# A change to a kernel

A Trainium2 kernel in Tile for eight cores. Each change is traced through the code before it is run; then its result is given, and at the end why.

## The inputs

From the reference program:

~~~python
kernel_name = 'mk_adaln_ffn_d1_seqx_r4_6d815f'
~~~

The reference program's inputs, by name, type and shape, before any split over the cores:

~~~text
x: bfloat16 [64, 64, 256]
cond_512: bfloat16 [64, 128]
L0_cond_down_project: bfloat16 [256, 64]
L0_cond_down_gamma: bfloat16 [128, 64]
L0_cond_down_beta: bfloat16 [128, 64]
L0_cond_up_project: bfloat16 [64, 256]
L0_cond_up_gamma: bfloat16 [128, 256]
L0_cond_up_beta: bfloat16 [128, 256]
L0_ffn_attn_norm_w: bfloat16 [256]
L0_ffn_ffn_norm_w: bfloat16 [256]
L0_ffn_qkv_w: bfloat16 [256, 1536]
L0_ffn_qkv_b: bfloat16 [1536]
L0_ffn_proj_w: bfloat16 [1024, 256]
L0_ffn_proj_b: bfloat16 [256]
L0_ffn_attn_sink: bfloat16 [16]
L0_ffn_gate_w: bfloat16 [256, 32]
L0_ffn_gate_b: bfloat16 [32]
L0_ffn_W_up: bfloat16 [32, 256, 512]
L0_ffn_W_down: bfloat16 [32, 256, 256]
~~~

## The kernel

This version passes the check below.

~~~python
import numpy as np
import concourse.bass as bass
from concourse import mybir
from concourse.kernels.custom_comms.mesh import tile_mesh_allgather_device
BF = mybir.dt.bfloat16
F16 = mybir.dt.float16
F32 = mybir.dt.float32
AF = mybir.ActivationFunctionType
ALU = mybir.AluOpType
AX = mybir.AxisListType
def input_shard_spec():
    ax = ("core_a", "core_b", "hbm")
    return {"x": (ax, None, None), "cond_512": (ax, None)}
def const_tables():
    pos = np.arange(64, dtype=np.float32) / 32.0
    inv = (1.0 / 150000.0 ** (np.arange(0, 64, 2, dtype=np.float32) / 64.0)).astype(np.float32)
    f = inv[:, None] * pos[None, :]
    cos = np.repeat(np.cos(f), 2, axis=0)
    sin = np.repeat(np.sin(f), 2, axis=0)
    cos = np.concatenate([cos, cos], 0)
    sin = np.concatenate([sin, sin], 0)
    rope = np.stack([cos, sin, cos / 8, sin / 8, sin / 8, -cos / 8], 1)
    ident = np.eye(128, dtype=np.float32)
    q = np.arange(128) % 64
    mask = np.where(np.arange(64)[None, :] > q[:, None], -1e30, 0.0).astype(np.float32)
    return np.concatenate([ident, rope.reshape(128, 384), mask], 1).astype(np.float32)
def bc(ap, axis, n):
    a = ap.unsqueeze(axis)
    shp = list(a.shape)
    shp[axis] = n
    return a.to_broadcast(shp)
def kernel(tc, ins, outs):
    nc = tc.nc
    E = 32
    x, cond = ins["x"], ins["cond_512"]
    L = {k[3:]: v for k, v in ins.items() if k.startswith("L0_")}
    import contextlib
    with contextlib.ExitStack() as st:
        wp = st.enter_context(tc.sbuf_pool(name="wp", bufs=1))
        bp = st.enter_context(tc.sbuf_pool(name="bp", bufs=1))
        sp = st.enter_context(tc.sbuf_pool(name="sp", bufs=2))
        pp = st.enter_context(tc.psum_pool(name="pp", bufs=6))
        def bank(dt=F32, shape=(128, 512)):
            return pp.tile(list(shape), dt, name="bk")
        def W(shape, dt, name):
            return wp.tile(list(shape), dt, name=name)
        x_sb = W([128, 4, 256], BF, "x_sb")
        cond_sb = W([8, 128], BF, "cond_sb")
        ctab = W([128, 576], F32, "ctab")
        dgb = W([128, 2, 64], BF, "dgb")
        ugb = W([128, 2, 256], BF, "ugb")
        pd = W([128, 2, 64], BF, "pd")
        pu = W([128, 256], BF, "pu")
        wq = W([128, 2, 1536], BF, "wq")
        qbv = W([1, 256], BF, "qbv")
        wo = W([128, 8, 256], BF, "wo")
        sink = W([128, 8], BF, "sink")
        wg = W([128, 2, 32], BF, "wg")
        gb = W([1, 32], BF, "gb")
        wup = W([128, E, 2, 512], BF, "wup")
        wdn = W([128, E, 2, 256], BF, "wdn")
        tabs = nc.inline_tensor(const_tables(), name="ctabs")
        nc.sync.dma_start(out=cond_sb[:], in_=cond[:, :])
        nc.sync.dma_start(out=x_sb[:], in_=x[:, :, :].flatten().rearrange("(i p d) -> p i d", p=128, d=256))
        nc.scalar.dma_start(out=ctab[:], in_=tabs[:, :])
        nc.scalar.dma_start(out=dgb[:, 0, :], in_=L["cond_down_gamma"][:, :])
        nc.scalar.dma_start(out=dgb[:, 1, :], in_=L["cond_down_beta"][:, :])
        nc.sync.dma_start(out=pd[:], in_=L["cond_down_project"][:, :].rearrange("(k p) h -> p k h", p=128))
        nc.sync.dma_start(out=ugb[:, 0, :], in_=L["cond_up_gamma"][:, :])
        nc.sync.dma_start(out=ugb[:, 1, :], in_=L["cond_up_beta"][:, :])
        nc.sync.dma_start(out=pu[0:64, :], in_=L["cond_up_project"][:, :])
        nc.sync.dma_start(out=pu[64:128, :], in_=L["cond_up_project"][:, :])
        nc.sync.dma_start(out=wq[:], in_=L["ffn_qkv_w"][:, :].rearrange("(k p) n -> p k n", p=128))
        with nc.allow_non_contiguous_dma("small vectors"):
            qkvb = L["ffn_qkv_b"]
            for hh in range(2):
                nc.gpsimd.dma_start(
                    out=sink[hh * 64:hh * 64 + 64, :].rearrange("p (g r) -> p g r", g=2),
                    in_=L["ffn_attn_sink"][:].rearrange("(g h r) -> h g r", g=2, h=2)[hh].partition_broadcast(64))
        vr = W([34, 128], BF, "vr")
        nc.gpsimd.memset(vr[:], 0.0)
        for hh in range(2):
            for g in range(2):
                o = g * 512 + hh * 256
                nc.gpsimd.dma_start(out=vr[g * 4:g * 4 + 4, hh * 64:hh * 64 + 64], in_=qkvb[o:o + 256].rearrange("(r d) -> r d", r=4))
        kb2 = qkvb[1024:1280].rearrange("(c p) -> c p", p=128)
        nc.gpsimd.dma_start(out=vr[8:10, :], in_=kb2)
        nc.gpsimd.dma_start(out=vr[10:12, :], in_=L["ffn_attn_norm_w"][:].rearrange("(k p) -> k p", p=128))
        nc.gpsimd.dma_start(out=vr[12:14, :], in_=L["ffn_ffn_norm_w"][:].rearrange("(k p) -> k p", p=128))
        nc.gpsimd.dma_start(out=vr[14:16, :], in_=L["ffn_proj_b"][:].rearrange("(k p) -> k p", p=128))
        kraw = W([34, 128], BF, "kraw")
        nc.gpsimd.dma_start(out=kraw[32:34, :], in_=kb2)
        nc.gpsimd.dma_start(out=qbv[:], in_=qkvb[1280:1536].unsqueeze(0))
        nc.gpsimd.dma_start(out=gb[:], in_=L["ffn_gate_b"][:].unsqueeze(0))
        wov = L["ffn_proj_w"][:, :].rearrange("(g h r d) n -> h d g r n", g=2, h=2, r=4)
        for hh in range(2):
            for g in range(2):
                nc.sync.dma_start(out=wo[hh * 64:hh * 64 + 64, g * 4:g * 4 + 4, :], in_=wov[hh][:, g])
        nc.sync.dma_start(out=wg[:], in_=L["ffn_gate_w"][:, :].rearrange("(k p) n -> p k n", p=128))
        for e in range(0, E, 4):
            nc.sync.dma_start(out=wup[:, e:e + 4].rearrange("p e k n -> p (e k) n"),
                              in_=L["ffn_W_up"][e:e + 4].rearrange("e (k p) n -> p (e k) n", p=128))
            nc.sync.dma_start(out=wdn[:, e:e + 4].rearrange("p e k n -> p (e k) n"),
                              in_=L["ffn_W_down"][e:e + 4].rearrange("e (k p) n -> p (e k) n", p=128))
        idb = W([128, 128], BF, "idb")
        idh = W([128, 128], F16, "idh")
        rope = W([128, 6, 64], F16, "rope")
        maskt = W([128, 64], BF, "maskt")
        ones = W([128, 128], BF, "ones")
        nc.vector.tensor_copy(idb[:], ctab[:, 0:128])
        nc.gpsimd.tensor_copy(idh[:], ctab[:, 0:128])
        nc.gpsimd.tensor_copy(rope[:].rearrange("p a b -> p (a b)"), ctab[:, 128:512])
        nc.gpsimd.tensor_copy(maskt[:], ctab[:, 512:576])
        nc.vector.memset(ones[:], 1.0)
        wkr = W([128, 2, 256], BF, "wkr")
        for k in range(2):
            src = wq[:, k, 1024:1280].rearrange("p (j t) -> p t j", t=2)
            dst = wkr[:, k, :].rearrange("p (j t) -> p t j", t=2)
            nc.gpsimd.tensor_scalar(dst[:, 0], src[:, 1], -1.0, None, op0=ALU.mult)
            nc.gpsimd.tensor_copy(dst[:, 1], src[:, 0])
        wqp = W([128, 2, 8, 128], BF, "wqp")
        for k in range(2):
            for g in range(2):
                nc.vector.tensor_copy(wqp[:, k, g * 4:g * 4 + 4, :].rearrange("p r (h d) -> p r h d", h=2),
                                      wq[:, k, g * 512:g * 512 + 512].rearrange("p (h r d) -> p r h d", h=2, r=4))
        kv_, rv_ = [z[32:34, :].rearrange("p (j t) -> p t j", t=2) for z in (kraw, vr)]
        nc.gpsimd.tensor_scalar(rv_[:, 0], kv_[:, 1], -1.0, None, op0=ALU.mult)
        nc.gpsimd.tensor_copy(rv_[:, 1], kv_[:, 0])
        vec = W([128, 34], F32, "vec")
        t = bank(BF, (128, 1024))
        nc.tensor.transpose(t[:, 0:34], vr[:], idb[0:34, 0:34])
        nc.vector.tensor_copy(vec[:], t[:, 0:34])
        qbf = vec[:, 0:8]
        nwf = vec[:, 10:14].rearrange("p (a k) -> p a k", a=2)
        pbf = vec[:, 14:16]
        kbf = [vec[:, 8:10], vec[:, 32:34]]
        sinkf = W([128, 8], F32, "sinkf")
        nc.vector.tensor_copy(sinkf[:], sink[:])
        condT = W([128, 8], BF, "condT")
        t = bank(BF, (128, 1024))
        nc.tensor.transpose(t[:, 0:8], cond_sb[:], idb[0:8, 0:8])
        nc.vector.tensor_copy(condT[:], t[:, 0:8])
        xT = W([128, 2, 512], BF, "xT")
        t = bank(BF, (128, 1024))
        for k in range(2):
            for i in range(4):
                nc.tensor.transpose(t[:, k * 512 + i * 128:k * 512 + i * 128 + 128], x_sb[:, i, k * 128:k * 128 + 128], idb[:])
        nc.scalar.copy(xT[:].rearrange("p k t -> p (k t)"), t[:])
        cdx = W([128, 8, 64], BF, "cdx")
        nc.vector.tensor_copy(cdx[:], bc(condT[:], 2, 64))
        wd = W([128, 2, 8, 64], BF, "wd")
        dbb = W([128, 8, 64], BF, "dbb")
        for hb in range(2):
            t = bank()
            t4 = t[:].rearrange("p (b two h) -> p b two h", b=4, two=2)
            for b in range(4):
                bb = hb * 4 + b
                nc.tensor.matmul(t[:, b * 128:b * 128 + 128], condT[:, bb:bb + 1].to_broadcast([128, 128]),
                                 dgb[:].rearrange("p a h -> p (a h)"), start=True, stop=True)
            nc.vector.tensor_tensor(wd[:, :, hb * 4:hb * 4 + 4, :], bc(pd[:], 2, 4), bc(t4[:, :, 0, :], 1, 2), op=ALU.mult)
            nc.scalar.copy(dbb[:, hb * 4:hb * 4 + 4, :], t4[:, :, 1, :])
        wu = W([128, 4, 256], BF, "wu")
        ubb = W([128, 4, 256], BF, "ubb")
        for i in range(4):
            t = bank()
            nc.tensor.matmul(t[:], cdx[:, 2 * i:2 * i + 2, :].rearrange("p a h -> p (a h)"),
                             ugb[:].rearrange("p a h -> p (a h)"), start=True, stop=True)
            nc.vector.tensor_tensor(wu[:, i, :], pu[:], t[:, 0:256], op=ALU.mult)
            nc.scalar.copy(ubb[:, i, :], t[:, 256:512])
        act = W([128, 4, 64], BF, "act")
        t = bank()
        for i in range(4):
            for par in range(2):
                b = 2 * i + par
                o = t[par * 64:par * 64 + 64, i * 64:i * 64 + 64]
                for n, lhs in enumerate([wd[:, 0, b, :], wd[:, 1, b, :], dbb[:, b, :], dbb[:, b, :]]):
                    nc.tensor.matmul(o, lhs, xT[:, n % 2, b * 64:b * 64 + 64], start=(n == 0), stop=(n == 3))
        nc.scalar.activation(act[:].rearrange("p i t -> p (i t)"), t[:, 0:256], AF.Relu)
        h0 = bp.tile([128, 2, 512], F32, name="h0")
        for par in range(2):
            t = bank()
            t4 = t[:].rearrange("p (d i q) -> p d i q", d=2, i=4)
            ph = slice(par * 64, par * 64 + 64)
            for d in range(2):
                nc.tensor.matmul(t4[:, d], idb[:], xT[:, d, :].rearrange("p (i a q) -> p a i q", a=2, q=64)[:, par],
                                 start=(d == 0), stop=False, skip_group_check=True)
            for d in range(2):
                for i in range(4):
                    for lhs in (wu, ubb):
                        nc.tensor.matmul(t4[:, d, i, :], lhs[ph, i, d * 128:d * 128 + 128],
                                         act[ph, i, :], start=False, stop=True, skip_group_check=True)
            for d in range(2):
                nc.scalar.copy(h0[:, d, :].rearrange("p (i a q) -> p a i q", a=2, q=64)[:, par], t4[:, d])
        def rmsnorm(src, wsel, name):
            out = W([128, 2, 512], F16, name)
            sq = sp.tile([128, 2, 512], BF, name="c2")
            nc.scalar.activation(sq[:], src[:], AF.Square, scale=1.0 / 16)
            t = bank()
            for k in range(2):
                nc.tensor.matmul(t[:], ones[:], sq[:, k, :], start=(k == 0), stop=(k == 1))
            rs = sp.tile([128, 512], F32, name="d2")
            nc.vector.tensor_scalar(rs[:], t[:], 1e-5, None, op0=ALU.add)
            nc.scalar.activation(rs[:], rs[:], AF.Ln)
            nc.scalar.activation(rs[:], rs[:], AF.Exp, scale=-0.5)
            for k in range(2):
                nc.vector.scalar_tensor_tensor(out[:, k, :], src[:, k, :], nwf[:, wsel, k:k + 1], rs[:], op0=ALU.mult, op1=ALU.mult)
            return out
        hT = rmsnorm(h0, 0, "hT")
        v_sb = W([128, 4, 256], F16, "v_sb")
        for i in range(4):
            t = bank()
            for k in range(2):
                nc.tensor.matmul(t[:, 0:256], hT[:, k, i * 128:i * 128 + 128], wq[:, k, 1280:1536], start=(k == 0), stop=False)
            nc.tensor.matmul(t[:, 0:256], ones[0:1, :], qbv[:], start=False, stop=True)
            nc.scalar.copy(v_sb[:, i, :], t[:, 0:256])
        kr = W([128, 2, 2, 512], F16, "kr")
        for gp in range(2):
            ab = sp.tile([128, 2, 512], F16, name="a2")
            for w in range(2):
                t = bank()
                for k in range(2):
                    lhs = wq[:, k, 1024 + gp * 128:1024 + gp * 128 + 128] if w == 0 else wkr[:, k, gp * 128:gp * 128 + 128]
                    nc.tensor.matmul(t[:], lhs, hT[:, k, :], start=(k == 0), stop=(k == 1))
                nc.scalar.activation(ab[:, w, :], t[:], AF.Identity, bias=kbf[w][:, gp:gp + 1])
            for s in range(2):
                tt = sp.tile([128, 2, 512], F16, name="b2")
                nc.vector.tensor_tensor(tt[:].rearrange("p w (b t) -> p w b t", b=8), ab[:].rearrange("p w (b t) -> p w b t", b=8),
                                        bc(rope[:, 2 + 2 * s:4 + 2 * s, :], 2, 8), op=ALU.mult)
                nc.vector.tensor_tensor(kr[:, gp, s, :], tt[:, 0, :], tt[:, 1, :], op=ALU.add)
        qr = bp.tile([128, 8, 2, 512], F16, name="big")
        for c in range(8):
            gp, r = divmod(c, 4)
            t = bank()
            for k in range(2):
                nc.tensor.matmul(t[:], wqp[:, k, c, :], hT[:, k, :], start=(k == 0), stop=(k == 1))
            qa = sp.tile([128, 512], F16, name="e1")
            nc.scalar.activation(qa[:], t[:], AF.Identity, bias=qbf[:, c:c + 1])
            nc.vector.tensor_tensor(qr[:, c].rearrange("p s (b t) -> p s b t", b=8),
                                    bc(qa[:].rearrange("p (b t) -> p b t", b=8), 1, 2),
                                    bc(rope[:, 0:2, :], 2, 8), op=ALU.mult)
        yT = W([128, 8, 512], F16, "yT")
        for i in range(4):
            p2 = sp.tile([128, 8, 2, 64], F16, name="a2")
            for par in range(2):
                b = 2 * i + par
                S = bank()
                S3 = S[:].rearrange("p (c k) -> p c k", c=8)
                nc.tensor.matmul(S[:], idb[:], bc(maskt[:], 1, 8), start=True, stop=False, skip_group_check=True)
                for c in range(8):
                    for hh in range(2):
                        hs = slice(hh * 64, hh * 64 + 64)
                        for s in range(2):
                            nc.tensor.matmul(S3[hs, c, :], qr[hs, c, s, b * 64:b * 64 + 64], kr[hs, c // 4, s, b * 64:b * 64 + 64],
                                             start=False, stop=True, skip_group_check=True)
                mx = sp.tile([128, 8], F32, name="mx")
                nc.vector.tensor_reduce(mx[:], S3, axis=AX.X, op=ALU.max)
                nc.vector.tensor_tensor(mx[:], mx[:], sinkf[:], op=ALU.max)
                dd = sp.tile([128, 8, 64], F32, name="c2")
                nc.vector.tensor_tensor(dd[:], S3, bc(mx[:], 2, 64), op=ALU.subtract)
                pe = sp.tile([128, 8, 64], F16, name="e1")
                nc.scalar.activation(pe[:], dd[:], AF.Exp)
                es = sp.tile([128, 8], F32, name="es")
                nc.vector.tensor_tensor(es[:], sinkf[:], mx[:], op=ALU.subtract)
                nc.scalar.activation(es[:], es[:], AF.Exp)
                sm = sp.tile([128, 8], F32, name="sm")
                nc.vector.tensor_reduce(sm[:], pe[:], axis=AX.X, op=ALU.add)
                nc.vector.tensor_tensor(sm[:], sm[:], es[:], op=ALU.add)
                nc.vector.reciprocal(sm[:], sm[:])
                nc.gpsimd.tensor_tensor(p2[:, :, par, :], pe[:], bc(sm[:], 2, 64), op=ALU.mult)
            pT = sp.tile([128, 8, 128], F16, name="b2")
            t = bank(F16, (128, 1024))
            for c in range(8):
                nc.tensor.transpose(t[:, c * 128:c * 128 + 128], p2[:, c].rearrange("p a k -> p (a k)"), idh[:])
            nc.scalar.copy(pT[:].rearrange("p c t -> p (c t)"), t[:])
            for par in range(2):
                yp = bank()
                y4 = yp[:].rearrange("p (g r q) -> p g r q", g=2, r=4)
                ps = slice(par * 64, par * 64 + 64)
                for gp in range(2):
                    for hh in range(2):
                        nc.tensor.matmul(y4[hh * 64:hh * 64 + 64, gp], v_sb[ps, i, (2 * gp + hh) * 64:(2 * gp + hh) * 64 + 64],
                                         pT[ps, gp * 4:gp * 4 + 4, hh * 64:hh * 64 + 64], start=True, stop=True, skip_group_check=True)
                b = 2 * i + par
                nc.scalar.copy(yT[:, :, b * 64:b * 64 + 64], yp[:].rearrange("p (c q) -> p c q", c=8))
        x2 = W([128, 2, 512], F32, "x2")
        for d in range(2):
            t = bank()
            for c in range(8):
                nc.tensor.matmul(t[:], wo[:, c, d * 128:d * 128 + 128], yT[:, c, :], start=(c == 0), stop=(c == 7))
            nc.vector.scalar_tensor_tensor(x2[:, d, :], t[:], pbf[:, d:d + 1], h0[:, d, :], op0=ALU.add, op1=ALU.add)
        h2 = rmsnorm(x2, 1, "h2")
        xs = bp.tile([128, 2, 512], F32, name="h0")
        nc.gpsimd.tensor_tensor(xs[:], x2[:], xT[:], op=ALU.add)
        lg = bank()
        for i in range(4):
            for k in range(2):
                nc.tensor.matmul(lg[:, i * 32:i * 32 + 32], h2[:, k, i * 128:i * 128 + 128], wg[:, k, :], start=(k == 0), stop=False)
            nc.tensor.matmul(lg[:, i * 32:i * 32 + 32], ones[0:1, :], gb[:], start=False, stop=True)
        lg3 = lg[:, 0:128].rearrange("p (i e) -> p i e", i=4)
        m8 = W([128, 4, 8], F32, "m8")
        for i in range(4):
            nc.vector.max(m8[:, i, :], lg3[:, i, :])
        msk = W([128, 4, 32], F32, "msk")
        nc.vector.tensor_tensor(msk[:], lg3, bc(m8[:, :, 3], 2, 32), op=ALU.is_ge)
        gd = W([128, 4, 32], F32, "gd")
        nc.vector.tensor_tensor(gd[:], lg3, bc(m8[:, :, 0], 2, 32), op=ALU.subtract)
        nc.scalar.activation(gd[:], gd[:], AF.Exp)
        nc.vector.tensor_tensor(gd[:], gd[:], msk[:], op=ALU.mult)
        gs = W([128, 4], F32, "gs")
        nc.vector.tensor_reduce(gs[:], gd[:], axis=AX.X, op=ALU.add)
        nc.vector.reciprocal(gs[:], gs[:])
        cw = W([128, 4, 32], BF, "cw")
        nc.vector.tensor_tensor(cw[:], gd[:], bc(gs[:], 2, 32), op=ALU.mult)
        cT = W([128, 512], BF, "cT")
        nc.gpsimd.memset(cT[:], 0.0)
        t = bank(BF, (128, 1024))
        for i in range(4):
            nc.tensor.transpose(t[0:32, i * 128:i * 128 + 128], cw[:, i, :], idb[:])
        nc.vector.tensor_copy(cT[0:32, :], t[0:32, 0:512])
        ya = [pp.tile([128, 512], F32, name=f"ya{d}", bufs=1) for d in range(2)]
        for e in range(E):
            cb = bank()
            nc.tensor.matmul(cb[:], idb[:, e:e + 1].to_broadcast([128, 128]), cT[:], start=True, stop=True)
            cbs = sp.tile([128, 512], BF, name="e1")
            nc.scalar.copy(cbs[:], cb[:])
            hh_ = sp.tile([128, 2, 512], BF, name="d2")
            for f in range(2):
                pu_, pg_ = bank(), bank()
                for k in range(2):
                    nc.tensor.matmul(pu_[:], wup[:, e, k, f * 128:f * 128 + 128], h2[:, k, :], start=(k == 0), stop=(k == 1))
                for k in range(2):
                    nc.tensor.matmul(pg_[:], wup[:, e, k, 256 + f * 128:256 + f * 128 + 128], h2[:, k, :], start=(k == 0), stop=(k == 1))
                sg = sp.tile([128, 512], BF, name="sg")
                nc.scalar.activation(sg[:], pg_[:], AF.Silu)
                uc = sp.tile([128, 512], BF, name="uc")
                nc.vector.tensor_tensor(uc[:], pu_[:], cbs[:], op=ALU.mult)
                nc.vector.tensor_tensor(hh_[:, f, :], uc[:], sg[:], op=ALU.mult)
            for d in range(2):
                for f in range(2):
                    nc.tensor.matmul(ya[d][:], wdn[:, e, f, d * 128:d * 128 + 128], hh_[:, f, :],
                                     start=(e == 0 and f == 0), stop=(e == E - 1 and f == 1))
        oT = W([128, 2, 512], BF, "oT")
        for d in range(2):
            nc.vector.tensor_tensor(oT[:, d, :], ya[d][:], xs[:, d, :], op=ALU.add)
        ob = W([128, 4, 256], BF, "ob")
        t = bank(BF, (128, 1024))
        for i in range(4):
            for d in range(2):
                nc.tensor.transpose(t[:, i * 256 + d * 128:i * 256 + d * 128 + 128], oT[:, d, i * 128:i * 128 + 128], idb[:])
        nc.vector.tensor_copy(ob[:].rearrange("p i d -> p (i d)"), t[:])
        every = bp.tile([128, 8, 1024], BF, name="big")
        tile_mesh_allgather_device(tc, every[:], ob[:].rearrange("p i d -> p (i d)"), "R p f -> S p R f", replica_groups=[list(range(8))])
        nc.sync.dma_start(out=outs[0][:, :, :].flatten().rearrange("(r i p d) -> p r i d", r=8, i=4, p=128),
                          in_=every[:].rearrange("p r (i d) -> p r i d", i=4))
~~~

## The check

Each version is built for the chip and then run in the instruction-level simulator with its race detector on. The run must end, and the outputs must be finite and agree with the reference within bounds. A version can fail by a data race, a semaphore race, a deadlock, NaN or inf, wrong values, a read of memory that it has not written, or a refusal by the build. The simulator fills memory that was never written with NaN and refuses most reads of bytes that still belong to an earlier tile. Tile gives a tile its slot at its first write; tiles of one tag take their slots in the order in which the code first writes them, while other ready work may be reordered; a deadlock over slots is found when the kernel is built.

## Change 1, to the kernel above

~~~diff
--- before.py
+++ after.py
@@ -23,7 +23,10 @@
     ident = np.eye(128, dtype=np.float32)
     q = np.arange(128) % 64
     mask = np.where(np.arange(64)[None, :] > q[:, None], -1e30, 0.0).astype(np.float32)
-    return np.concatenate([ident, rope.reshape(128, 384), mask], 1).astype(np.float32)
+    tri = (np.arange(128)[:, None] < np.arange(32)[None, :]).astype(np.float32)
+    ev = np.arange(128, dtype=np.float32)[:, None]
+    iota = np.broadcast_to(np.arange(128, dtype=np.float32)[None, :], (128, 128))
+    return np.concatenate([ident, rope.reshape(128, 384), mask, tri, ev, iota], 1).astype(np.float32)
 def bc(ap, axis, n):
     a = ap.unsqueeze(axis)
     shp = list(a.shape)
@@ -46,7 +49,7 @@
             return wp.tile(list(shape), dt, name=name)
         x_sb = W([128, 4, 256], BF, "x_sb")
         cond_sb = W([8, 128], BF, "cond_sb")
-        ctab = W([128, 576], F32, "ctab")
+        ctab = W([128, 737], F32, "ctab")
         dgb = W([128, 2, 64], BF, "dgb")
         ugb = W([128, 2, 256], BF, "ugb")
         pd = W([128, 2, 64], BF, "pd")
@@ -317,37 +320,97 @@
         for i in range(4):
             nc.tensor.transpose(t[0:32, i * 128:i * 128 + 128], cw[:, i, :], idb[:])
         nc.vector.tensor_copy(cT[0:32, :], t[0:32, 0:512])
-        ya = [pp.tile([128, 512], F32, name=f"ya{d}", bufs=1) for d in range(2)]
-        for e in range(E):
-            cb = bank()
-            nc.tensor.matmul(cb[:], idb[:, e:e + 1].to_broadcast([128, 128]), cT[:], start=True, stop=True)
-            cbs = sp.tile([128, 512], BF, name="e1")
-            nc.scalar.copy(cbs[:], cb[:])
-            hh_ = sp.tile([128, 2, 512], BF, name="d2")
+        NS, ST = 128, 48
+        tri = ctab[0:32, 576:608]
+        ev = ctab[0:32, 608:609]
+        iota = ctab[0:32, 609:737]
+        mskb = W([128, 4, 32], BF, "mskb")
+        nc.gpsimd.tensor_copy(mskb[:], msk[:])
+        t = bank()
+        for i in range(4):
+            nc.tensor.matmul(t[0:32, i:i + 1], mskb[:, i, :], ones[:, 0:1], start=True, stop=True)
+        acb = W([32, 4], BF, "acb")
+        nc.vector.tensor_scalar(acb[:], t[0:32, 0:4], 0.5, None, op0=ALU.is_ge)
+        trib = W([32, 32], BF, "trib")
+        nc.gpsimd.tensor_copy(trib[:], tri)
+        rk = bank()
+        nc.tensor.matmul(rk[0:32, 0:4], trib[:], acb[:], start=True, stop=False, skip_group_check=True)
+        for j in range(1, 4):
+            nc.tensor.matmul(rk[0:32, j:4], ones[0:32, 0:32], acb[:, 0:4 - j], start=False, stop=True, skip_group_check=True)
+        slot = W([32, 4], F32, "slot")
+        nc.vector.scalar_tensor_tensor(slot[:], rk[0:32, 0:4], 1.0, acb[:], op0=ALU.add, op1=ALU.mult)
+        sel = W([32, 4, NS], BF, "sel")
+        iop = W([32, NS], F32, "iop")
+        nc.gpsimd.tensor_scalar(iop[:], iota, 1.0, None, op0=ALU.add)
+        nc.vector.tensor_tensor(sel[:], bc(iop[:], 1, 4), bc(slot[:], 2, NS), op=ALU.is_equal)
+        evb = W([32, 1], BF, "evb")
+        nc.gpsimd.tensor_copy(evb[:], ev)
+        tvb = W([32, 4], BF, "tvb")
+        for i in range(4):
+            nc.gpsimd.memset(tvb[:, i:i + 1], float(i))
+        t = bank()
+        for i in range(4):
+            nc.tensor.matmul(t[0:1, 0:NS], evb[:], sel[:, i, :], start=(i == 0), stop=(i == 3))
+        for i in range(4):
+            nc.tensor.matmul(t[0:1, NS:2 * NS], tvb[:, i:i + 1], sel[:, i, :], start=(i == 0), stop=(i == 3))
+        for i in range(4):
+            nc.tensor.matmul(t[0:1, 2 * NS:2 * NS + 1], acb[:, i:i + 1], ones[0:32, 0:1], start=(i == 0), stop=(i == 3))
+        lst = W([1, 2 * NS + 8], mybir.dt.int32, "lst")
+        nc.vector.tensor_copy(lst[:, 0:2 * NS + 1], t[0:1, 0:2 * NS + 1])
+        t = bank()
+        for i in range(4):
+            nc.tensor.matmul(t[:, 0:NS], cT[0:32, i * 128:i * 128 + 128], sel[:, i, :], start=(i == 0), stop=(i == 3))
+        csel = W([128, NS], F32, "csel")
+        nc.vector.tensor_copy(csel[:], t[:, 0:NS])
+        xhi = W([128, 2, 512], BF, "xhi")
+        xlo = W([128, 2, 512], BF, "xlo")
+        nc.gpsimd.tensor_copy(xhi[:], xs[:])
+        nc.gpsimd.tensor_tensor(xlo[:], xs[:], xhi[:], op=ALU.subtract)
+        ya = pp.tile([128, 4, 256], F32, name="ya", bufs=1)
+        for i in range(4):
+            for d in range(2):
+                for n, z in enumerate((xhi, xlo)):
+                    nc.tensor.matmul(ya[:, i, d * 128:d * 128 + 128], z[:, d, i * 128:i * 128 + 128], idb[:],
+                                     start=(i % 2 == 0 and d == 0 and n == 0), stop=True, skip_group_check=True)
+        wupf = wup[:].rearrange("p e k n -> p e (k n)")
+        wdnf = wdn[:].rearrange("p e k n -> p e (k n)")
+        PE = mybir.EngineType.PE
+        def step(ve, vt, ccol):
+            ug = pp.tile([128, 512], F32, name="bk")
+            for k in range(2):
+                nc.tensor.matmul(ug[:], h2[:, k, bass.ds(vt * 128, 128)], wupf[:, bass.ds(ve, 1), k * 512:k * 512 + 512].rearrange("p a n -> p (a n)"),
+                                 start=(k == 0), stop=(k == 1))
+            sg = sp.tile([128, 256], BF, name="sg", bufs=3)
+            nc.scalar.activation(sg[:], ug[:, 256:512], AF.Silu)
+            hm = sp.tile([128, 256], BF, name="hm", bufs=3)
+            nc.vector.scalar_tensor_tensor(hm[:], ug[:, 0:256], ccol, sg[:], op0=ALU.mult, op1=ALU.mult)
+            tp = pp.tile([128, 1024], BF, name="bk")
             for f in range(2):
-                pu_, pg_ = bank(), bank()
-                for k in range(2):
-                    nc.tensor.matmul(pu_[:], wup[:, e, k, f * 128:f * 128 + 128], h2[:, k, :], start=(k == 0), stop=(k == 1))
-                for k in range(2):
-                    nc.tensor.matmul(pg_[:], wup[:, e, k, 256 + f * 128:256 + f * 128 + 128], h2[:, k, :], start=(k == 0), stop=(k == 1))
-                sg = sp.tile([128, 512], BF, name="sg")
-                nc.scalar.activation(sg[:], pg_[:], AF.Silu)
-                uc = sp.tile([128, 512], BF, name="uc")
-                nc.vector.tensor_tensor(uc[:], pu_[:], cbs[:], op=ALU.mult)
-                nc.vector.tensor_tensor(hh_[:, f, :], uc[:], sg[:], op=ALU.mult)
-            for d in range(2):
-                for f in range(2):
-                    nc.tensor.matmul(ya[d][:], wdn[:, e, f, d * 128:d * 128 + 128], hh_[:, f, :],
-                                     start=(e == 0 and f == 0), stop=(e == E - 1 and f == 1))
-        oT = W([128, 2, 512], BF, "oT")
-        for d in range(2):
-            nc.vector.tensor_tensor(oT[:, d, :], ya[d][:], xs[:, d, :], op=ALU.add)
+                nc.tensor.transpose(tp[:, f * 128:f * 128 + 128], hm[:, f * 128:f * 128 + 128], idb[:])
+            hT_ = sp.tile([128, 256], BF, name="hmT", bufs=3)
+            nc.scalar.copy(hT_[:], tp[:, 0:256])
+            for f in range(2):
+                nc.tensor.matmul(ya[:, bass.ds(vt, 1), :].rearrange("p a n -> p (a n)"), hT_[:, f * 128:f * 128 + 128],
+                                 wdnf[:, bass.ds(ve, 1), f * 256:f * 256 + 256].rearrange("p a n -> p (a n)"),
+                                 start=False, stop=True, skip_group_check=True)
+        for s0 in range(0, ST, 8):
+            _, ves = nc.values_load_multi_w_load_instructions(lst[0:1, s0:s0 + 8], engines=(PE,), min_val=0, max_val=E - 1,
+                                                              skip_runtime_bounds_check_because="an expert index by construction")
+            _, vts = nc.values_load_multi_w_load_instructions(lst[0:1, NS + s0:NS + s0 + 8], engines=(PE,), min_val=0, max_val=3,
+                                                              skip_runtime_bounds_check_because="a tile index by construction")
+            for j in range(8):
+                step(ves[j], vts[j], csel[:, s0 + j:s0 + j + 1])
+        nact = nc.values_load(lst[0:1, 2 * NS:2 * NS + 1], min_val=0, max_val=NS, skip_runtime_bounds_check_because="a count of 128 flags")
+        with tc.If(nact > ST):
+            with tc.For_i(ST, nact, 1) as s:
+                (ve,) = nc.values_load_multi_w_load_instructions(lst[0:1, bass.ds(s, 1)], engines=(PE,), min_val=0, max_val=E - 1,
+                                                                 skip_runtime_bounds_check_because="an expert index by construction")[1]
+                (vt,) = nc.values_load_multi_w_load_instructions(lst[0:1, bass.ds(s + NS, 1)], engines=(PE,), min_val=0, max_val=3,
+                                                                 skip_runtime_bounds_check_because="a tile index by construction")[1]
+                step(ve, vt, csel[:, bass.ds(s, 1)])
         ob = W([128, 4, 256], BF, "ob")
-        t = bank(BF, (128, 1024))
-        for i in range(4):
-            for d in range(2):
-                nc.tensor.transpose(t[:, i * 256 + d * 128:i * 256 + d * 128 + 128], oT[:, d, i * 128:i * 128 + 128], idb[:])
-        nc.vector.tensor_copy(ob[:].rearrange("p i d -> p (i d)"), t[:])
+        for i in range(2):
+            nc.vector.tensor_copy(ob[:, 2 * i:2 * i + 2, :], ya[:, 2 * i:2 * i + 2, :])
         every = bp.tile([128, 8, 1024], BF, name="big")
         tile_mesh_allgather_device(tc, every[:], ob[:].rearrange("p i d -> p (i d)"), "R p f -> S p R f", replica_groups=[list(range(8))])
         nc.sync.dma_start(out=outs[0][:, :, :].flatten().rearrange("(r i p d) -> p r i d", r=8, i=4, p=128),
~~~

### Trace

1. The diff in order.
 - `const_tables` gains `tri` (32 columns), `ev` (1) and `iota` (128).
 - `ctab` goes from 576 to 737 fp32 columns.
 - The dense expert loop goes, with its tiles `cbs` (tag e1), `hh_` (tag d2), `sg`, `uc` and both `ya{d}`. `oT` and the output transposes go too.
 - New `wp` tiles: `mskb`, `acb`, `trib`, `slot`, `sel`, `iop`, `evb`, `tvb`, `lst`, `csel`, `xhi`, `xlo`.
 - PSUM `ya` becomes one tile [128,4,256] F32.
 - New `sp` tiles with `bufs=3`: `sg`, `hm`, `hmT`.
 - 48 unrolled steps use register indices, then `tc.If`/`tc.For_i` covers slots 48 to nact.
 - `ob` is copied from `ya` in two halves.

2. Table columns. 128+384+64 = 576, then tri 576:608, ev 608:609, iota 609:737. The total of 737 equals the new `ctab` width, and one DMA writes all of it. Each of the three slices takes rows 0:32, all written.

3. Is the slot numbering right? `trib` has lhsT[k,m] = (k<m), so rk[m,i] counts active experts below m in tile i. Trip j=1 adds the whole-column sum of tile 0 to column 1, of tile 1 to column 2, and of tile 2 to column 3. j=3 adds tile 0 to column 3. So rk is the tile-major rank. `slot` is rank+1 where active and 0 elsewhere, while `iop` holds 1..128, so an inactive pair matches nothing. All 128 possible pairs fit NS=128, and integers to 31 are exact in bf16.

4. PSUM flags for `rk`: the first matmul writes columns 0:4 with `start=True`; later ones touch columns inside those and add. For the `t[0:1]` lists, three groups run one after another in one bank. The next group's start clears bits but not data, which the Trainium skill's PSUM page states, so a finished group's numbers survive. `csel` accumulates four tiles with start only on i=0, and is closed in the same way.

5. Does `lst` have an unwritten read? It is 264 int32 wide and 0:257 is written. Reads are 0:48, 128:176, 256, and in the loop s and s+128, at most 255. The unwritten tail 257:264 is never read. Slots past nact give e=0, tile 0 and csel=0, a harmless zero contribution; with h2 finite, 0 times Silu stays 0.

6. `ya` seeding. [128,4,256] F32 is 4096 B, two banks; i=0,1 lie in the first and i=2,3 in the second. Start is set at i=0 and i=2 with d=0, n=0. For i=1, d=0, n=0 the bits are clear, so it overwrites, and n=1 adds the low part. Expert matmuls then add 256 columns at `vt`, 1 KiB, within one bank. PSUM count: bk 6 banks plus ya 2 is 8, exactly full, as before with two one-bank `ya` tiles.

7. One step, numerically. `h2[:, k, ds(vt*128,128)]` is [128,128] and `wupf[:, ve, k*512:…]` is [128,512], so `ug` is [token,512], one bank. Up is 0:256 and gate 256:512, matching the old indices f*128 and 256+f*128. `hm` takes one PSUM tensor, an SBUF tensor and a [128,1] F32 scalar: legal for VectorE. Two transposes place f-chunks on partitions; `wdnf[:, ve, f*256:…]` matches `wdn[:, e, f, :]`. GpSimd's new compute instructions read only SBUF: `msk`, `ctab` slices, `xs`, `xhi`.

8. Removed waits. `oT` and its transposes carried the wait on `ya`; the `ob` copies now read `ya` itself, so Tile derives the dependence from those accesses. `xs` reaches the result through `xhi`+`xlo`, losing about 2^-16 relative. Values are sound.

9. Does SBUF still hold everything? All three pools stay open together, so tags add up, each times bufs. Bytes per partition, rounded to 32.
 - First DMA group through `gb`: 2048 + 256 + 2976 (ctab) + 256 + 1024 + 256 + 512 + 6144 + 512 + 4096 + 32 + 128 + 64 = 18304.
 - `wup` 65536 and `wdn` 32768: 116608.
 - vr, kraw, idb, idh 1024; rope 768; maskt 128; ones 256; wkr 1024; wqp 4096: 123904.
 - vec 160, sinkf 32, condT 32, xT 2048, cdx 1024, wd 2048, dbb 1024, wu 2048, ubb 2048, act 512: 134880.
 - hT 2048, v_sb 2048, kr 4096, yT 8192, x2 4096, h2 2048: 157408.
 - m8 128, msk 512, gd 512, gs 32, cw 256, cT 1024, ob 2048: 161920.
 - New: mskb 256, acb 32, trib 64, slot 32, sel 1024, iop 512, evb 32, tvb 32, lst 1056, csel 512, xhi 2048, xlo 2048 = 7648: 169568.

10. `bp`: h0 4096 and big 16384, giving 190048. `sp`: c2, d2, a2, b2 each 2×2048 = 16384; e1 2×1024 = 2048; mx, es, sm 192; sg, hm, hmT each 3×512 = 4608. Total 213280.

11. Against the limit: the Trainium skill's SBUF page gives 224 KiB active less 16 KiB descriptor scratch, so 208 KiB = 212992. The new total is 288 bytes over. Is rounding responsible? Without it ctab, sink, vec, condT, gs, acb, slot, evb and tvb give back 28+16+24+16+16+24+16+30+24 = 194, leaving 213086, still 94 over. `lst` on one partition still costs its bytes on all 128.

12. Cross-check with the old version: subtract 7648 new, 672 of ctab and 4608 of sp, and add oT 2048, sg 2048 and uc 2048: 206496, which fits by 6496. That agrees with its passing. The change grows the total by 6784, more than the room.

13. Remaining: the registers (16 PE values per group of eight) and how the `If` body's waits are built are not shown in printed lines; no fault is drawn from them.

14. Weighing: routing arithmetic, flags and banks all close. Space exceeds the stated budget by a narrow margin, and any build with that budget would meet it before the simulator starts. The doubt is whether the builder's exact reserve is 16 KiB, since the page says "≈208 KiB". The forecast is a refusal for lack of SBUF space.

Verdict before the run: the build refuses it (chance of passing: 27 in 100).

### Result

The version was refused by the build.

~~~text
ValueError: Not enough space for pool "sp" with 22.6875 kb per partition, max_allocated=0 in MemoryType.SB. There was 22.25 kb per partition left
Pool allocated at kernel.py:55
~~~

## Trying a fix

Steps 9 to 11 found it. Step 10's `sp` share, 23232 bytes, is the message's 22.6875 kb; 22.25 kb (22784) was left, so the excess is 448 bytes, not 288. `xhi` and `xlo` are short-lived and fit existing `sp` slots, freeing 4096.

~~~diff
--- before.py
+++ after.py
@@ -363,6 +363,6 @@
         csel = W([128, NS], F32, "csel")
         nc.vector.tensor_copy(csel[:], t[:, 0:NS])
-        xhi = W([128, 2, 512], BF, "xhi")
-        xlo = W([128, 2, 512], BF, "xlo")
+        xhi = sp.tile([128, 2, 512], BF, name="a2")
+        xlo = sp.tile([128, 2, 512], BF, name="b2")
         nc.gpsimd.tensor_copy(xhi[:], xs[:])
         nc.gpsimd.tensor_tensor(xlo[:], xs[:], xhi[:], op=ALU.subtract)
~~~

Tags `a2` and `b2` already hold 2048 bytes per buffer, so `sp` stays at 22.6875 kb while `wp` shrinks by 4096 bytes, leaving 3648 bytes spare. The attention tiles in those slots are finished before the seeds, so no circular slot wait arises. The remaining risk is what the refusal hid: register pressure from 48 indexed steps, waits around `tc.If` and the loop, or space wanted by the gather. Chance of passing: 76 in 100.

The patched version passed the check.

The run confirms that the space freed lets the build through, and that registers, `tc.If` waits and the gather raise no fault in the check; the patched version was not run on a chip. It cures the fault for the check. The `a2` and `b2` slots add no new order: `xs` already depends, through `x2` and `yT`, on the attention tiles. Lowering `sg`, `hm` and `hmT` to `bufs=2` would free 1536 bytes, also enough by the count.

## Why change 1 failed

Pools that are open together must fit one per-partition budget, and each tag reserves its bufs times its largest tile. The refusal itself applies that rule, and the Trainium skill's SBUF page gives about 208 KiB. Before the change the room left in that budget protected these lines: the growth of 6784 bytes, 6272 in `wp` and 512 in `sp`, is more than it.

On a chip. The build refuses this version, so no program exists and nothing reaches a chip.

The trace in hindsight. The forecast was right, and for the right cause. Steps 9 to 11 decided it by adding every tag in bytes.

Step 11's "288 bytes over" is false: the message gives 448. The tile sums recount correctly (190048 for `wp` and `bp`, 213280 in all), so the space open to pools was likely 212832, not 212992; no printed line explains the other 160 bytes. Step 11's "still 94 over" rests on the same limit and becomes likely 254 over, so its point that rounding is not responsible stands. Step 12's "fits by 6496" becomes likely 6336, still less than the growth of 6784.

The refusal settles step 14's doubt about the exact reserve: the space left to the pools was no larger than step 11 assumed, and likely 160 bytes smaller. Step 13 left registers and `If` waits open; the refusal says nothing of them, and the patched version, which keeps those lines, passed the check.

To carry over. When a change adds or enlarges tiles or raises `bufs`, sum all pools open together per tag in bytes, rounded and times `bufs`, against the budget. If the sum is over, check whether a new tile fits an existing tag whose earlier tiles can finish their last reads without waiting for the new tile.
